# A change to a kernel

A Trainium2 kernel in Tile. Each change is traced through the code before it is run; then its result is given, and at the end why.

## The kernel

This version passes the check below. Parts that the changes do not touch are left out, as marked.

~~~python
from contextlib import ExitStack
from functools import partial
import concourse.bass as bass
import concourse.tile as tile
from concourse import mybir
from concourse._compat import with_exitstack
F32 = mybir.dt.float32
AF = mybir.ActivationFunctionType
ALU = mybir.AluOpType
AX = mybir.AxisListType
PSUM = bass.MemoryType.PSUM
P = 128
KT = 2
TB = 512
NCH = TB // P
TA = 256
NCA = TA // P
EPS = 1e-5
C_ID, C_CAUS, C_MEAN, C_NH, C_HM, C_HM2, C_WIN, C_END = 0, 128, 256, 384, 512, 520, 536, 792
V_C = 0
V_A = 4
VA = {"bq": 0, "bk": 2, "bo": 4, "g1": 6, "b1": 8, "g2": 10, "b2": 12, "bf1": 14, "bf2": 22}
VA_N = 24
V_F = V_A + 3 * VA_N
VF = {"lg": 0, "lb": 2, "b1a": 4, "b1g": 10, "b2": 16}
VF_N = 18
V_END = V_F + 2 * VF_N
HID_CH = [128] * 5 + [42]
@with_exitstack
def block_kernel(ctx: ExitStack, tc: tile.TileContext, t: dict, out: bass.AP):
    nc = tc.nc
    x_in = t["x"]
    B, S, D = x_in.shape
    NB = S // TB
    LA = t["Wq"].shape[0]
    DFF = t["W1"].shape[2]
    NF = DFF // P
    LF = t["wqkv"].shape[0]
    INNER = t["wo"].shape[1]
    HID = t["w2"].shape[1]
    NH = 8
    const = ctx.enter_context(tc.tile_pool(name="const", bufs=1))
    xdram = ctx.enter_context(tc.tile_pool(name="xdram", bufs=1, space=bass.MemoryType.DRAM))
    vec = const.tile([P, V_END], F32, name="vec")
    nc.sync.dma_start(vec, t["vecs"])
    cst = const.tile([P, C_END], F32, name="cst")
# ... lines 47 to 54 left out
    eps_t = const.tile([P, 1], F32, name="eps_t")
    nc.gpsimd.memset(eps_t, EPS)
    eps_d = const.tile([P, 1], F32, name="eps_d")
    nc.gpsimd.memset(eps_d, 16e-6)
    mod = const.tile([P, 6, KT, B], F32, name="mod")
    omt = const.tile([P, LA, 2, 4, 2, 8], F32, name="omt")
    bvb = const.tile([P, LA, D], F32, name="bvb")
    om_rep = const.tile([P, LA, 8], F32, name="om_rep")
# ... lines 63 to 68 left out
    NROW = R_G0 + 4 * B
    nc.scalar.preload_act_table_set("natural_log_exp_and_others")
    WHEN_A = {
# ... lines 72 to 88 left out
    RAMP = [
# ... lines 90 to 102 left out
    SETUP_A = [-0.84, -0.15, 0.15, 0.16, 0.25, 2.8, 3.8, 4.8, 5.3]
    TAIL_A = 49.6
    WHEN = {
# ... lines 106 to 114 left out
    FIRST = [
# ... lines 116 to 120 left out
    TAKES = {"q": ("cosq", "cq"), "k": ("ck", "cosk"), "v": ("cv",)}
    FEED = 0.32
    def parked(name, shape):
        return {
            (b, n): xdram.tile(shape, F32, tag=f"{name}{b}{n}", name=f"{name}{b}{n}")
            for b in range(B)
            for n in range(NB)
        }
    xmid = parked("x", [P, NCH, D])
    hmid = parked("h", [P, KT, TB])
    shared = ctx.enter_context(tc.tile_pool(name="wAF", bufs=1))
    ROOM = 3072
    nt = S // P
    NFH = len(HID_CH)
    def load_attn(l):
        wqkv = shared.tile([P, ROOM], F32, tag="wa0", name="wqkv").rearrange("p (k n) -> p k n", k=KT)
        nc.sync.dma_start(wqkv, t["wqkv"][l].rearrange("(k p) n -> p k n", p=P))
        room = shared.tile([P, ROOM], F32, tag="wb0", name="rsn_wo")
        rsn = room[:, : nt * P].rearrange("p (t i d) -> p t i d", i=2, d=64)
        nc.sync.dma_start(rsn, t["rope_s"])
        room2 = shared.tile([P, ROOM], F32, tag="wa1", name="rc_qks")
# ... lines 142 to 149 left out
    def scale_tables(rc, rsn, qks):
        for hf in range(2):
            nc.gpsimd.tensor_tensor(
                rsn[:, :, :, 32 * hf : 32 * hf + 32],
                rsn[:, :, :, 32 * hf : 32 * hf + 32],
                qks[:, :, 32 * (1 - hf) : 32 * (1 - hf) + 32].unsqueeze(1).to_broadcast([P, nt, 2, 32]),
                ALU.mult,
            )
        nc.vector.tensor_tensor(rc, rc, qks.unsqueeze(1).to_broadcast([P, nt, 2, 64]), ALU.mult)
    AW, GW = HID_CH[0] * (NFH - 1), HID_CH[-1]
    G_AT = 64
    def load_mlp(l):
        W1W = 2 * AW + G_AT + GW
        w1 = shared.tile([P, ROOM], F32, tag="wb1", name="w1")[:, : KT * W1W].rearrange(
            "p (k n) -> p k n", k=KT
        )
        src = t["w1"][l].rearrange("(k p) n -> p k n", p=P)
        nc.gpsimd.memset(w1[:, :, 2 * AW + GW : 2 * AW + G_AT], 0.0)
        for dst, at, w in (
            (0, 0, AW), (AW, HID, AW), (2 * AW, AW, GW), (2 * AW + G_AT, HID + AW, GW)
        ):
            nc.sync.dma_start(w1[:, :, dst : dst + w], src[:, :, at : at + w])
        return w1
    def load_w2(pool, l):
        w2 = pool.tile([P, NFH, D], F32, tag="w2", name="w2")
        nc.sync.dma_start(
            w2[:, : NFH - 1, :], t["w2"][l, :AW, :].rearrange("(k p) n -> p k n", p=P)
        )
        for m in range(KT):
            nc.sync.dma_start(
                w2[G_AT * m : G_AT * m + GW, NFH - 1, m * P : (m + 1) * P],
                t["w2"][l, AW:, m * P : (m + 1) * P],
            )
        return w2
    attn_w, mlp_w, last = {}, {}, []
    psum = ctx.enter_context(tc.tile_pool(name="psum", bufs=1, space=PSUM))
    def bank(name):
        return psum.tile([P, TB], F32, tag="ps", name=name, bufs=8)
    with ExitStack() as c1:
        rp = c1.enter_context(tc.tile_pool(name="rA", bufs=2))
        fp = c1.enter_context(tc.tile_pool(name="featA", bufs=2))
        sp = c1.enter_context(tc.tile_pool(name="smallA", bufs=2))
        hp = c1.enter_context(tc.tile_pool(name="hA", bufs=3))
        work = c1.enter_context(tc.tile_pool(name="workA", bufs=2))
        wp = c1.enter_context(tc.tile_pool(name="wA", bufs=1))
        brow = wp.tile([P, NROW, D], F32, name="brow")
        def load_x(b, n):
            xin = work.tile([P, NCA, D], F32, tag="xin", name="xin", bufs=3)
            nc.sync.dma_start(
                xin, x_in[b, n * TA : (n + 1) * TA, :].rearrange("(c p) d -> p c d", p=P)
            )
            return xin
        wmod = wp.tile([P, ROOM], F32, tag="wa2", name="wmod").rearrange("p (k n) -> p k n", k=KT)
        stage = wp.tile([P, ROOM], F32, tag="wb2", name="stage")
# ... lines 204 to 207 left out
        W = {}
        def load_weights(l, *names):
            pool = shared if l < 2 else wp
            if (0, l) not in W:
                for i, r in enumerate("ab"):
                    W[i, l] = pool.tile([P, ROOM], F32, tag=f"w{r}{l}", name=f"w{r}{l}")
# ... lines 214 to 233 left out
        def staged(*shape):
            n = 1
            for d in shape:
                n *= d
            stage_at[0] += n
            a = stage[:, stage_at[0] - n : stage_at[0]]
            names = "abc"[: len(shape)]
            return a.rearrange(
                f"p ({' '.join(names)}) -> p {' '.join(names)}", **dict(zip(names, shape))
            )
# ... lines 244 to 247 left out
        rows_out = xdram.tile([NROW * KT, P], F32, name="rows_out")
        def col(i, *parts):
            op = parts[2] if len(parts) > 2 else ALU.add
            if len(parts) == 1:
                nc.vector.tensor_copy(cols[:, i, :], parts[0])
            else:
                nc.vector.tensor_tensor(cols[:, i, :], parts[0], parts[1], op)
        def va(l, name):
            o = V_A + l * VA_N + VA[name]
            return vec[:, o : o + KT]
        def spread(lo, hi):
            n = (hi - lo) * KT
            tp = bank("rowtp")[:n, :P]
            nc.tensor.transpose(tp, cols[:, lo:hi, :].rearrange("p a k -> p (a k)"), ident)
            turned_ = turned_cols.pop()[:n]
            nc.scalar.copy(turned_, tp)
            nc.gpsimd.dma_start(rows_out[lo * KT : hi * KT], turned_)
            nc.gpsimd.dma_start(
                brow[:, lo:hi, :].rearrange("p a d -> p (a d)"),
                rows_out[lo * KT : hi * KT].rearrange("a c -> (a c)").partition_broadcast(P),
            )
        def condition(lo, hi, pm):
            for m in range(lo * KT, hi * KT):
                for kt in range(KT):
                    nc.tensor.matmul(
                        pm[:, m * B : (m + 1) * B],
                        wmod[:, kt, m * P : (m + 1) * P],
                        sg[:, kt * B : (kt + 1) * B],
                        start=(kt == 0),
                        stop=(kt == KT - 1),
                    )
        def conditioned(lo, hi, pm):
            nc.vector.tensor_copy(
                mod[:, lo:hi].rearrange("p a k b -> p (a k b)"), pm[:, lo * KT * B : hi * KT * B]
            )
            for i in (1, 4):
                if lo <= i < hi:
                    nc.vector.tensor_scalar(mod[:, i], mod[:, i], 1.0, None, ALU.add)
# ... lines 286 to 302 left out
        def first_norm(normed, turned):
            with tc.manual_schedule(
                engines={getattr(mybir.EngineType, e) for e in ("PE", "DVE", "Activation")}
            ):
# ... lines 307 to 320 left out
                h = hp.tile([P, KT, TA], F32, tag="h", name="h0")
# ... lines 322 to 357 left out
        def norm_steps(got, dn=None):
            def stats(c):
                if c == 0:
                    got["mv"] = work.tile([P, NCA, 2], F32, tag="mv", name="mv", bufs=4)
                bs = work.tile([P, 6], F32, tag="bs", name="bs")
                nc.vector.bn_stats(bs, got["x"][:, c, :])
                nc.vector.bn_aggr(got["mv"][:, c, :], bs)
            def dev():
                rs = got["rs"] = work.tile([P, NCA], F32, tag="rs", name="rs", bufs=4)
                nc.scalar.activation(rs, got["mv"][:, :, 1], AF.Ln, bias=eps_t)
                nc.scalar.activation(rs, rs, AF.Exp, scale=-0.5)
            def norm(c):
                if c == 0:
                    got["dn"] = (
                        work.tile([P, NCA, D], F32, tag="dn", name="dn", bufs=3) if dn is None else dn()
# ... lines 373 to 380 left out
                )
            return partial(stats, 0), partial(stats, 1), dev, partial(norm, 0), partial(norm, 1)
        def normed(src):
            got = {"x": src}
            for f in norm_steps(got):
                f()
            return got["dn"]
        def turned_to_psum(dn):
            tp = bank("ntp").rearrange("p (k c) -> p k c", k=KT)
            for kt in range(KT):
                for c in range(NCA):
                    nc.tensor.transpose(
                        tp[:, kt, c * P : (c + 1) * P], dn[:, c, kt * P : (kt + 1) * P], ident
                    )
            return tp
        def from_psum(tp, dst, gain, bias):
            for kt in range(KT):
                nc.scalar.activation(dst[:, kt, :], tp[:, kt, :], AF.Identity, bias=bias(kt), scale=gain(kt))
        def turned(dn, dst, gain, bias):
            from_psum(turned_to_psum(dn), dst, gain, bias)
        def scaled(dn, gi, bi, plus=None):
            r = work.tile([P, NCA, D], F32, tag="res", name="res", bufs=6)
            add = brow[:, bi, :].unsqueeze(1).to_broadcast([P, NCA, D])
            if plus is not None:
                nc.gpsimd.tensor_tensor(plus, plus, add, ALU.add)
                add = plus
            nc.gpsimd.tensor_tensor(r, dn, brow[:, gi, :].unsqueeze(1).to_broadcast([P, NCA, D]), ALU.mult)
            nc.gpsimd.tensor_tensor(r, r, add, ALU.add)
            return r
        state = {}
        zsum = {}
        zero = rp.tile([P, 1], F32, tag="zero", name="zero", bufs=1)
        nc.gpsimd.memset(zero, 0.0)
        par = rp.tile([P, 2], F32, tag="par", name="par", bufs=1)
        vpads = [
            rp.tile([P, NCA, 8, 4, 16], F32, tag=f"vp{i}", name=f"vp{i}", bufs=1) for i in range(2)
# ... lines 417 to 425 left out
        OPEN = 4
        def favor_layer(k):
# ... lines 428 to 433 left out
            def v(name, i=0):
                return vec[:, va + VA[name] + i : va + VA[name] + i + 1]
            def op(*names):
                def put(f):
                    for i, name in enumerate(names):
                        ops[name] = partial(f, i) if len(names) > 1 else f
                return put
            def both_halves(t):
                return t.rearrange("p (g c) -> p g c", g=KT)
# ... lines 443 to 445 left out
                def _():
                    inp["x"] = early.pop(blk) if blk in early else load_x(b, n)
# ... lines 448 to 450 left out
            if k > 0:
                @op("T2")
                def _():
                    got["tp"] = turned_to_psum(flow[blk]["dn"])
                @op("h")
                def _():
                    h = got["h"] = hp.tile([P, KT, TA], F32, tag="h", name="h")
                    if first:
                        gain, bias = (lambda i: mod[:, 1, i, b : b + 1]), (lambda i: mod[:, 0, i, b : b + 1])
                    else:
                        p_ = V_A + (l - 1) * VA_N
                        gain, bias = (
                            lambda i, o=p_ + VA[w]: vec[:, o + i : o + i + 1] for w in ("g2", "b2")
                        )
                    from_psum(got["tp"], h, gain, bias)
# ... lines 466 to 468 left out
            def _():
                gi, bi = (R_G0 + b, R_B0 + b) if first else (R_G2 + l - 1, R_B2 + l - 1)
                got["hres"] = scaled(flow[blk]["dn"], gi, bi)
            @op("Pq", "Pk")
            def _(i):
                pq = got["pq", i] = both_halves(bank("pq"))
                for g in range(KT):
                    for kt in range(KT):
                        nc.tensor.matmul(
                            pq[:, g, :],
                            W[("Wq", "Wk")[i], l][:, kt, g * P : (g + 1) * P],
                            got["h"][:, kt, :],
                            start=(kt == 0),
                            stop=(kt == KT - 1),
                        )
            def own_rows(hf):
                return slice(64 * hf, 64 * hf + 64), slice(64 - 64 * hf, 128 - 64 * hf)
            @op("xq0", "xq1", "xk0", "xk1")
            def _(j):
                i, hf = divmod(j, 2)
                if hf == 0:
                    got["xs", i] = fp.tile([P, 2, KT, TA], F32, tag="xs", name="xs", bufs=2)
                o = va + VA[("bq", "bk")[i]]
                bias = vec[:, o : o + KT].unsqueeze(2).to_broadcast([P, KT, TA])
                own, _ = own_rows(hf)
                nc.vector.tensor_tensor(got["xs", i][own, hf], got["pq", i][own], bias[own], ALU.add)
            @op("sq0", "sq1", "sk0", "sk1")
            def _(j):
                i, hf = divmod(j, 2)
                own, other = own_rows(hf)
                nc.scalar.activation(got["xs", i][other, hf], got["xs", i][own, hf], AF.Square)
            @op("Pv")
            def _():
                pv = got["pv"] = bank("pv").rearrange("p (c d) -> p c d", c=NCA)
                for c in range(NCA):
                    for kt in range(KT):
                        nc.tensor.matmul(
                            pv[:, c, :],
                            got["h"][:, kt, c * P : (c + 1) * P],
                            W["Wv", l][:, kt, :],
                            start=(kt == 0),
                            stop=(kt == KT - 1),
                        )
            vp = vpads[k % len(vpads)]
            @op("vp0", "vp1")
            def _(c):
                nc.vector.tensor_tensor(
                    vp[:, c, :, 0::3, :],
                    got["pv"][:, c, :].rearrange("p (i q d) -> p i q d", q=2, d=16),
                    bvb[:, l, :].rearrange("p (i q d) -> p i q d", q=2, d=16),
                    ALU.add,
                )
# ... lines 521 to 538 left out
            def _(j):
                ft = got["ft", j] = fp.tile([P, KT, TA], F32, tag=("fq", "fk")[j], name="ft", bufs=2 - j)
                nc.scalar.activation(ft, got["pu", j], AF.Exp)
            @op("qe0", "qe1")
            def _(q):
                if q == 0:
                    got["qe"] = sp.tile([P, KT, 2, TA], F32, tag="qe", name="qe", bufs=1)
                nc.vector.tensor_scalar(
                    got["qe"][:, :, q, :], got["ft", 0], par[:, q : q + 1], None, ALU.mult
                )
            @op("z0", "z1")
            def _(g):
                if g == 0:
                    got["z"] = fp.tile([P, KT, TA], F32, tag="z", name="z", bufs=1)
                zb = zsum.get((b, l))
                nc.vector.tensor_tensor_scan(
                    got["z"][:, g, :],
                    got["ft", 1][:, g, :],
                    zero.to_broadcast([P, TA]),
                    0.0 if zb is None else zb[:, g : g + 1],
                    ALU.add,
                    ALU.add,
                )
            @op("zl")
            def _():
                zsum[b, l] = sp.tile([P, KT], F32, tag=f"z{b}{l}", name="zl")
                nc.gpsimd.tensor_copy(zsum[b, l].unsqueeze(2), got["z"][:, :, TA - 1 : TA])
            @op("zm")
            def _():
                nc.gpsimd.tensor_tensor(got["z"], got["ft", 0], got["z"], ALU.mult)
            @op("K")
            def _():
                tk = got["tk"] = bank("tk").rearrange("p (c g f) -> p c g f", c=NCA, g=KT)
                for c in range(NCA):
                    for g in range(KT):
                        nc.tensor.transpose(tk[:, c, g, :], got["ft", 1][:, g, c * P : (c + 1) * P], ident)
            @op("ktm")
            def _():
                got["ktm"] = fp.tile([P, NCA, KT, P], F32, tag="ktm", name="ktm", bufs=1)
                nc.scalar.copy(got["ktm"], got["tk"])
# ... lines 579 to 595 left out
            def _(j):
                c, i = divmod(j, 4)
                am = got["att", c, i] = sp.tile([P, 2 * KT, P], F32, tag="att", name="att", bufs=10)
                nc.vector.tensor_tensor(
                    am,
                    got["sc", c][i].rearrange("p g q c -> p (g q) c"),
                    caus.unsqueeze(1).to_broadcast([P, 2 * KT, P]),
                    ALU.mult,
                )
            @op("M")
            def _():
                su = got["su"] = bank("su").rearrange("p (c g f) -> p c g f", c=NCA, g=KT)
                for c in range(NCA):
                    for g in range(KT):
                        nc.tensor.matmul(
                            su[:, c, g, :],
                            got["ktm"][:, c, g, :],
                            vp[:, c, 4 * g : 4 * g + 4, 0::3, :],
                            start=True,
                            stop=True,
                        )
            @op("sum")
            def _():
                sm = got["sm"] = sp.tile([P, NCA, KT, P], F32, tag="sum", name="sum", bufs=1)
                nc.vector.tensor_tensor(
                    sm.rearrange("p c g (h d) -> p (c g) h d", h=8),
                    got["su"].rearrange("p c g (h d) -> p (c g) h d", h=8),
                    hmask.unsqueeze(1).unsqueeze(3).to_broadcast([P, NCA * KT, 8, 16]),
                    ALU.mult,
                )
            @op("half")
            def _():
                old = state.get((b, l))
                if old is None:
                    got["states"] = [None, got["sm"][:, 0]]
                else:
                    half = sp.tile([P, KT, P], F32, tag="stm", name="sth")
                    nc.gpsimd.tensor_tensor(half, old, got["sm"][:, 0], ALU.add)
                    got["states"] = [old, half]
            @op("st")
            def _():
                if (b, l) not in state:
                    state[b, l] = sp.tile([P, KT, P], F32, tag=f"st{b}{l}", name="st", bufs=1)
                nc.gpsimd.tensor_tensor(state[b, l], got["states"][1], got["sm"][:, 1], ALU.add)
            @op("D")
            def _():
                den = got["den"] = both_halves(bank("den"))
                for g in range(KT):
                    nc.tensor.matmul(den[:, g, :], nhalf, got["z"][:, g, :], start=True, stop=True)
            @op("r0")
            def _():
                got["rb"] = fp.tile([P, KT, TA], F32, tag="rb", name="rb", bufs=1)
                nc.scalar.activation(got["rb"], got["den"], AF.Ln, bias=eps_d, scale=-2.0)
            @op("r1")
            def _():
                nc.scalar.activation(got["rb"], got["rb"], AF.Exp, scale=-1.0)
# ... lines 652 to 682 left out
            def _():
                got["aT"] = fp.tile([P, KT, TA], F32, tag="aT", name="aT", bufs=1)
                nc.vector.tensor_tensor(got["aT"], got["nd"], got["rb"], ALU.mult)
            @op("O")
            def _():
                po = got["po"] = bank("po").rearrange("p (c d) -> p c d", c=NCA)
                for c in range(NCA):
                    for kt in range(KT):
                        nc.tensor.matmul(
                            po[:, c, :],
                            got["aT"][:, kt, c * P : (c + 1) * P],
                            W["Wo", l][:, kt, :],
                            start=(kt == 0),
                            stop=(kt == KT - 1),
                        )
            mid, end = {}, {}
            def sums(into, name, src):
                def f(c):
                    if c == 0:
                        into["x"] = work.tile([P, NCA, D], F32, tag="s", name=name)
                    nc.vector.tensor_tensor(
                        into["x"][:, c, :], got[src][:, c, :], got["hres"][:, c, :], ALU.add
                    )
                return f
# ... lines 707 to 710 left out
            def _():
                got["tp"] = turned_to_psum(mid["dn"])
            @op("h1")
            def _():
                got["h1"] = hp.tile([P, KT, TA], F32, tag="h1", name="h1", bufs=2)
                from_psum(got["tp"], got["h1"], lambda i: v("g1", i), lambda i: v("b1", i))
            @op("resA")
            def _():
                got["hres"] = scaled(mid["dn"], R_G1 + l, R_B1 + l)
            @op(*(f"f{f}" for f in range(NF)))
            def _(f):
                pf = got["pf", f] = bank("pf")[:, :TA]
                for kt in range(KT):
                    nc.tensor.matmul(
                        pf,
                        W["W1", l][:, kt, f * P : (f + 1) * P],
                        got["h1"][:, kt, :],
                        start=(kt == 0),
                        stop=(kt == KT - 1),
                    )
            @op(*(f"r{f}_" for f in range(NF)))
            def _(f):
                fr = got["fr", f] = work.tile([P, TA], F32, tag="fr", name="fr", bufs=3)
                nc.scalar.activation(fr, got["pf", f], AF.Relu, bias=v("bf1", f))
            @op(*(f"g{f}" for f in range(NF)))
            def _(f):
                if f == 0:
                    got["acc"] = bank("acc").rearrange("p (c d) -> p c d", c=NCA)
                for c in range(NCA):
                    nc.tensor.matmul(
                        got["acc"][:, c, :],
                        got["fr", f][:, c * P : (c + 1) * P],
                        W["W2", l][:, f, :],
                        start=(f == 0 and c == 0),
                        stop=(f == NF - 1),
                        skip_group_check=True,
                    )
# ... lines 748 to 754 left out
            if last_one and not ends:
                x1 = {}
                @op("xl")
                def _():
                    got["xin"] = load_x(b, n)
                @op("x2")
                def _():
                    x1["x"] = scaled(end["dn"], R_GE + b, R_BE + b, got["xin"])
                    at = n * NCA % NCH
                    nc.sync.dma_start(xmid[b, n * TA // TB][:, at : at + NCA, :], x1["x"])
# ... lines 765 to 767 left out
                def _():
                    got["tp3"] = turned_to_psum(x1["dn"])
                @op("hm")
                def _():
                    hm = hp.tile([P, KT, TA], F32, tag="hm", name="hm", bufs=1)
                    from_psum(
                        got["tp3"], hm, lambda i: mod[:, 4, i, b : b + 1], lambda i: mod[:, 3, i, b : b + 1]
                    )
                    at = n * NCA % NCH
                    nc.sync.dma_start(hmid[b, n * TA // TB][:, :, at * P : at * P + TA], hm)
            return ops
        def next_weights():
            attn_w[0] = load_attn(0)
            room = shared.tile([P, ROOM], F32, tag="wb1", name="last")
            for i in range(2):
                last.append(
                    room[:, i * B * NCA * D : (i + 1) * B * NCA * D].rearrange(
                        "p (b c d) -> p b c d", b=B, c=NCA
                    )
                )
            last.append(
                room[:, 2 * B * NCA * D : (2 * B * NCA + 2 * B) * D].rearrange("p (a d) -> p a d", d=D)
            )
# ... lines 791 to 797 left out
            )
        steps = []
        for k in range(len(blocks) * LA):
            for name, f in favor_layer(k).items():
                steps.append((k + WHEN_A[name] + (RAMP[k].get(name, 0.0) if k < len(RAMP) else 0.0), k, f))
        setup = rest_of_setup()
        steps += [(w, 0, partial(next, setup)) for w in SETUP_A]
        steps.append((len(blocks) * LA - 2.0, 0, next_weights))
        steps.append((len(blocks) * LA + 0.5, 0, lambda: scale_tables(*attn_w[0][1:4])))
        steps.sort(key=lambda e: e[:2])
        every = [getattr(mybir.EngineType, e) for e in ("PE", "DVE", "Activation", "Pool")]
        with tc.issue_after(last_first):
            for engines, lo, hi in ((every, -9.0, TAIL_A), (every[:1], TAIL_A, 99.0)):
                with tc.manual_schedule(engines=set(engines)):
                    for w, _, f in steps:
                        if lo <= w < hi:
                            f()
    with ExitStack() as c2:
        NS = 2 * B * NB
        work = c2.enter_context(tc.tile_pool(name="workF", bufs=8))
        vp_ = c2.enter_context(tc.tile_pool(name="valF", bufs=5))
        strms = [
            c2.enter_context(tc.tile_pool(name=f"strm{i}", bufs=k)) for i, k in enumerate((NB, NS - NB))
        ]
        wp = c2.enter_context(tc.tile_pool(name="wF", bufs=1))
        ap_ = c2.enter_context(tc.tile_pool(name="attF", bufs=2))
        turns = [0]
        def stream_tile(name):
            k = int(turns[0] % NS >= NB)
            turns[0] += 1
            return strms[k].tile([P, 2 * TB + 2], F32, tag="s", name=name)
        def new_stream(b, n, before):
            s = stream_tile(f"s_{b}_{n}")
            if before is None:
                nc.gpsimd.memset(s[:, TB : TB + 1], 0.0)
            else:
                nc.gpsimd.tensor_copy(s[:, TB : TB + 1], before[:, 2 * TB : 2 * TB + 1])
            return s
        def rows(s):
            return [s[:, :TB], s[:, TB + 1 : 2 * TB + 1]]
        entry = {}
        def load_stream(b, n):
            s = entry[b, n] = stream_tile(f"s_{b}_{n}")
            own = slice(0, TB if n < NB - 1 else TB - TA)
            if n == 0:
                nc.gpsimd.memset(s[:, TB : TB + 1], 0.0)
            else:
                nc.sync.dma_start(s[:, TB : TB + 1], hmid[b, n - 1][:, 1, TB - 1 :])
            for kt in range(KT):
                nc.sync.dma_start(rows(s)[kt][:, own], hmid[b, n][:, kt, own])
        load_stream(0, 0)
        win_r = wp.tile([P, 2 * P], F32, name="win_r")
        def turn_mask():
            for i in range(2):
                nc.gpsimd.tensor_copy(win_r[:, i * P : (i + 1) * P], win[:, (1 - i) * P : (2 - i) * P])
# ... lines 853 to 856 left out
        kT = ap_.tile([P, NH // 2, 4, P], F32, name="kT", bufs=1)
        def v(l, name, i=0, rows_=P):
            o = V_F + l * VF_N + VF[name] + i
            return vec[:rows_, o : o + 1]
        def load_mlp_late(l):
            mlp_w[l] = load_mlp(l)
            w2s[l] = load_w2(wp, l)
        def attn_tile(l, b, n, c):
# ... lines 865 to 876 left out
            def op(*names):
                def put(f):
                    for i, name in enumerate(names):
                        ops[name] = (lambda i=i: f(i)) if len(names) > 1 else f
                return put
            def stream():
                return streams[l][b, n]
            def halves(t):
                return (
                    t.rearrange("p (k c) -> p k c", k=KT)[:, :, cs],
                    t[:, : 2 * TB].rearrange("p (k c) -> p k c", k=KT)[:, :, cs],
                )
            def new(name, shape, tag=None, **kw_):
                got[name] = ap_.tile(shape, F32, tag=tag or name, name=name, **kw_)
                return got[name]
            def big(name, shape):
                got[name] = work.tile(shape, F32, tag="w4", name=name)
                return got[name]
            @op("q", "k", "v")
            def _(i):
                s, wqkv = stream(), attn_w[l][0]
                pq = got["pq", i] = bank("pqkv")
                for kt in range(KT):
                    nc.tensor.matmul(
                        pq,
                        s[:, kt * TB + c * P : kt * TB + (c + 1) * P],
                        wqkv[:, kt, i * INNER : (i + 1) * INNER],
                        start=(kt == 0),
                        stop=(kt == KT - 1),
                    )
            @op("cosq", "cosk")
            def _(i):
                if i == 0:
                    big("qk", [P, 2, NH, 64])
                nc.vector.tensor_tensor(
                    got["qk"][:, i],
                    got["pq", i].rearrange("p (h d) -> p h d", d=64),
                    attn_w[l][1][:, ti, i].unsqueeze(1).to_broadcast([P, NH, 64]),
                    ALU.mult,
                )
            @op("cq", "ck")
            def _(i):
                if i == 0:
                    big("raw", [P, 2, NH, 64])
                nc.scalar.copy(got["raw"][:, i].rearrange("p h d -> p (h d)"), got["pq", i])
            @op("cv")
            def _():
                vt = vp_.tile([P, INNER], F32, tag="v", name="v")
                nc.scalar.copy(vt, got["pq", 2])
                vals[l, b, ti] = vt
            @op("sq")
            def _():
                sq = big("sq", [P, 2 * NH, 64])
                nc.scalar.activation(sq, got["raw"].rearrange("p i h d -> p (i h) d"), AF.Square)
            @op("rot")
            def _():
                rot, rsn = big("rot", [P, 2, NH, 64]), attn_w[l][2]
                for hf in range(2):
                    lo, hi = 32 * hf, 32 * (1 - hf)
                    nc.gpsimd.tensor_tensor(
                        rot[:, :, :, lo : lo + 32],
                        got["raw"][:, :, :, hi : hi + 32],
                        rsn[:, ti, :, lo : lo + 32].unsqueeze(2).to_broadcast([P, 2, NH, 32]),
                        ALU.mult,
                    )
            @op("red")
            def _():
                ss = got["ss"] = vp_.tile([P, 2 * NH], F32, tag="ss", name="ss", bufs=2)
                nc.vector.tensor_reduce(ss, got["sq"], AX.X, ALU.add)
                nc.vector.tensor_scalar(ss, ss, 1e-24, None, ALU.max)
            @op("ln")
            def _():
                rn = got["rn"] = bank("rn")[:, : 2 * NH]
                nc.scalar.activation(got["ss"], got["ss"], AF.Ln)
                nc.scalar.activation(rn, got["ss"], AF.Exp, scale=-0.5)
            @op("add")
            def _():
                nc.gpsimd.tensor_tensor(got["qk"], got["qk"], got["rot"], ALU.add)
            @op("nrm")
            def _():
                qk3 = got["qk"].rearrange("p i h d -> p (i h) d")
                nc.vector.tensor_tensor(
                    qk3, qk3, got["rn"].unsqueeze(2).to_broadcast([P, 2 * NH, 64]), ALU.mult
                )
            @op("tp")
            def _():
                for i in range(2):
                    tp = got["tp", i] = bank("tp").rearrange("p (k c) -> p k c", c=P)
                    flat = got["qk"][:, i].rearrange("p h d -> p (h d)")
                    for pr in range(NH // 2):
                        nc.tensor.transpose(tp[:, pr, :], flat[:, pr * P : (pr + 1) * P], ident)
            @op("qT")
            def _():
                nc.scalar.copy(new("qT", [P, NH // 2, P]), got["tp", 0])
            @op("kT")
            def _():
                nc.vector.tensor_copy(kT[:, :, at, :], got["tp", 1])
# ... lines 974 to 1005 left out
            def of(name, hg):
                return got[name][:, 4 * hg : 4 * hg + 4]
            @op("ng0", "ng1")
            def _(hg):
                nc.vector.tensor_scalar(of("mx", hg), of("mx", hg), -1.0, None, ALU.mult)
            @op("ex0", "ex1")
            def _(hg):
                if hg == 0:
                    new("sum", [P, NH])
                pm = got["pm", hg]
                for hd in range(4):
                    nc.scalar.activation(
                        pm[:, hd, :],
                        pm[:, hd, :],
                        AF.Exp,
                        bias=of("mx", hg)[:, hd : hd + 1],
                        accum_out=of("sum", hg)[:, hd : hd + 1],
                    )
            @op("rc0", "rc1")
            def _(hg):
                nc.vector.reciprocal(of("sum", hg), of("sum", hg))
            @op("nm0", "nm1")
            def _(hg):
                pm = got["pm", hg]
                nc.gpsimd.tensor_tensor(
                    pm, pm, of("sum", hg).unsqueeze(2).to_broadcast([P, 4, kw]), ALU.mult
                )
            @op("p0", "p1")
            def _(hg):
                for pr in range(2 * hg, 2 * hg + 2):
                    tp = bank("ptp")[:, : 2 * nj * P].rearrange("p (u j c) -> p u j c", u=2, j=nj)
                    got["ptp", pr] = tp
                    for u in range(2):
                        for j in range(nj):
                            nc.tensor.transpose(
                                tp[:, u, j, :],
                                got["pm", hg][:, 2 * (pr % 2) + u, j * P : (j + 1) * P],
                                ident,
                            )
            def take(pr):
                got["pT", pr] = ap_.tile([P, 2, nj, P], F32, tag="pT", name="pT", bufs=4)
                (nc.vector.tensor_copy if pr % 2 else nc.scalar.copy)(got["pT", pr], got["ptp", pr])
            @op("pa0", "pa1")
            def _(hg):
                take(2 * hg)
            @op("pb0", "pb1")
            def _(hg):
                take(2 * hg + 1)
# ... lines 1054 to 1069 left out
            def _():
                nc.vector.tensor_copy(new("oT", [P, NH // 2, P]), got["av"])
            @op("po")
            def _():
                po = got["po"] = bank("po2")[:, : KT * P].rearrange("p (m c) -> p m c", m=KT)
                wo = attn_w[l][4]
                for m in range(KT):
                    for k in range(INNER // P):
                        nc.tensor.matmul(
                            po[:, m, :],
                            wo[:, k, m * P : (m + 1) * P],
                            got["oT"][:, k, :],
                            start=(k == 0),
                            stop=(k == INNER // P - 1),
                        )
            @op("y")
            def _():
                mid = mids[l]
                if c == 0:
                    mid[b, n] = new_stream(b, n, mid.get((b, n - 1)))
                y, s = halves(mid[b, n])[0], halves(stream())[0]
                nc.vector.tensor_tensor(y, got["po"], s, ALU.add)
            def both(a):
                t = got["both"] = ap_.tile([P, P], F32, tag="both", name="both")
                nc.gpsimd.tensor_tensor(t, a[:, 0, :], a[:, 1, :], ALU.add)
            def mean_of(name):
                m = got[name] = bank(name)[:, :P]
                nc.tensor.matmul(m, mean_w, got["both"], start=True, stop=True)
            def wide(m):
                return m.unsqueeze(1).to_broadcast([P, KT, P])
            @op("b0")
            def _():
                both(halves(mids[l][b, n])[1])
            @op("me")
            def _():
                mean_of("mean")
            @op("d")
            def _():
                d = new("d", [P, KT, P])
                nc.vector.tensor_tensor(d, halves(mids[l][b, n])[1], wide(got["mean"]), ALU.subtract)
            @op("sqq")
            def _():
                nc.scalar.activation(new("sqq", [P, KT, P]), got["d"], AF.Square)
            @op("b1")
            def _():
                both(got["sqq"])
            @op("va")
            def _():
                mean_of("var")
            @op("r")
            def _():
                rs = new("rs", [P, P])
                if (b, ti) == (B - 1, nt - 1):
                    nc.scalar.preload_act_table_set("natural_log_exp_and_others")
                nc.scalar.activation(rs, got["var"], AF.Ln, bias=eps_t)
                nc.scalar.activation(got["var"], rs, AF.Exp, scale=-0.5)
            @op("dm")
            def _():
                nc.vector.tensor_tensor(halves(stream())[1], got["d"], wide(got["var"]), ALU.mult)
            @op("i")
            def _():
                if c == NCH - 1:
                    for kt in range(KT):
                        h = stream()[:, kt * TB : (kt + 1) * TB]
                        nc.scalar.activation(
                            h, h, AF.Identity, bias=v(l, "lb", kt), scale=v(l, "lg", kt)
                        )
            return ops
        def finish_block(l, b, n, acc):
            y = mids[l][b, n]
            last = l == LF - 1
            if not last:
                nxt = streams[l + 1]
                z = new_stream(b, n, nxt.get((b, n - 1)))
                zr = rows(z)
                nxt[b, n] = z
            else:
                z = work.tile([P, KT, TB], F32, tag="w4", name="z")
                zr = [z[:, 0, :], z[:, 1, :]]
            parts = 2 if last and (b, n) == (B - 1, NB - 1) else 1
            if last:
                xt = work.tile([P, NCH, D], F32, tag="w4", name="xl")
                nc.sync.dma_start(xt, xmid[b, n])
            for i in range(parts):
                cs = slice(i * TB // parts, (i + 1) * TB // parts)
                for m in range(KT):
                    nc.vector.scalar_tensor_tensor(
                        zr[m][:, cs], acc[m][:, cs], v(l, "b2", m), rows(y)[m][:, cs], ALU.add, ALU.add
                    )
                if last:
                    for m in range(KT):
                        nc.scalar.activation(
                            zr[m][:, cs], zr[m][:, cs], AF.Identity, scale=mod[:, 5, m, b : b + 1]
                        )
            if last:
                return zr, xt, parts
        def write_block(b, n, zr, xt, parts):
            res = work.tile([P, NCH, D], F32, tag="w4", name="res")
            for c2_ in range(NCH // 2):
                tp = bank("ztp").rearrange("p (u d) -> p u d", u=2)
                for u in range(2):
                    c = 2 * c2_ + u
                    for m in range(KT):
                        nc.tensor.transpose(
                            tp[:, u, m * P : (m + 1) * P], zr[m][:, c * P : (c + 1) * P], ident
                        )
                half = slice(2 * c2_, 2 * c2_ + 2)
                nc.vector.tensor_tensor(res[:, half, :], tp, xt[:, half, :], ALU.add)
                if parts > 1:
                    (nc.sync, nc.scalar)[c2_].dma_start(
                        out[b, n * TB + c2_ * TA : n * TB + (c2_ + 1) * TA, :].rearrange(
                            "(c p) d -> p c d", p=P
                        ),
                        res[:, half, :],
                    )
            if parts == 1:
                nc.sync.dma_start(
                    out[b, n * TB : (n + 1) * TB, :].rearrange("(c p) d -> p c d", p=P), res
                )
        def mlp(l, apart, leave):
            tiles = [(b, n, f) for b in range(B) for n in range(NB) for f in range(NFH)]
            ge, ready = {}, None
            w1, w2 = mlp_w[l], w2s[l]
            for i, (b, n, f) in enumerate(tiles):
                if l + 1 < LF and i == NFH:
                    attn_w[l + 1] = load_attn(l + 1)
                if l + 1 < LF and i == 3 * NFH:
                    scale_tables(*attn_w[l + 1][1:4])
                hb, w = streams[l][b, n], HID_CH[f]
                pg = bank("pg")
                if f < NFH - 1:
                    pa = bank("pa")
                    parts = ((pg, AW + f * P, P), (pa, f * P, P))
                    gate = pg
                else:
                    pa = pg
                    parts = ((pg, 2 * AW, G_AT + GW),)
                    gate = pg[G_AT : G_AT + w, :]
                for pt, off, m in parts:
                    for kt in range(KT):
                        nc.tensor.matmul(
                            pt[:m, :],
                            w1[:, kt, off : off + m],
                            hb[:, kt * TB : (kt + 1) * TB],
                            start=(kt == 0),
                            stop=(kt == KT - 1),
                        )
                def gated():
                    ge[i] = ap_.tile([P, TB], F32, tag="ge", name="ge", bufs=3)
                    nc.scalar.activation(ge[i][:w, :], gate, AF.Gelu, bias=v(l, "b1g", f, w))
                    nc.vector.scalar_tensor_tensor(
                        ge[i][:w, :], pa[:w, :], v(l, "b1a", f, w), ge[i][:w, :], ALU.add, ALU.mult
                    )
                    if f == NFH - 1:
                        nc.vector.tensor_copy(ge[i][G_AT : G_AT + w, :], ge[i][:w, :])
                if i not in apart:
                    gated()
                if ready:
                    write_block(*ready)
                    ready = None
                if i > 0:
                    ready = second(l, i - 1, tiles[i - 1], ge.pop(i - 1), w2)
                if i in apart:
                    yield
                    gated()
                if i in leave:
                    nc.scalar.preload_act_table_set("natural_log_exp_and_others")
                yield
            ready = second(l, len(tiles) - 1, tiles[-1], ge.pop(len(tiles) - 1), w2)
            if ready:
                yield
                write_block(*ready)
        accs = [None]
        def second(l, i, tile_, g, w2):
            b, n, f = tile_
            w = HID_CH[f]
            if f == 0:
                accs[0] = [bank("acc") for _ in range(KT)]
            acc = accs[0]
            for m in range(KT):
                rs_ = slice(G_AT * m, G_AT * m + w) if f == NFH - 1 else slice(0, w)
                nc.tensor.matmul(
                    acc[m],
                    w2[rs_, f, m * P : (m + 1) * P],
                    g[rs_, :],
                    start=(f == 0),
                    stop=(f == NFH - 1),
                )
            if f == NFH - 1:
                done = finish_block(l, b, n, acc)
                return done and (b, n, *done)
        def last_sum(b, i):
            dn, x, rows_ = last[0][:, b], last[1][:, b], last[2]
            if i == 0:
                nc.gpsimd.tensor_tensor(
                    x, x, rows_[:, B + b].unsqueeze(1).to_broadcast([P, NCA, D]), ALU.add
                )
            elif i == 1:
                nc.gpsimd.tensor_tensor(
                    dn, dn, rows_[:, b].unsqueeze(1).to_broadcast([P, NCA, D]), ALU.mult
                )
            else:
                nc.gpsimd.tensor_tensor(x, x, dn, ALU.add)
                nc.sync.dma_start(xmid[b, NB - 1][:, NCH - NCA :, :], x)
        last_mv = {}
        def last_stats(b, c):
            if c == 0:
                last_mv[b] = vp_.tile([P, 3, NCA], F32, tag="lastmv", name="lastmv", bufs=2)
            bs = vp_.tile([P, 6], F32, tag="lastbs", name="lastbs", bufs=2)
            nc.vector.bn_stats(bs, last[1][:, b, c, :])
            nc.vector.bn_aggr(last_mv[b][:, :2, c], bs)
        def last_dev(b):
            rs = last_mv[b][:, 2, :]
            nc.scalar.activation(rs, last_mv[b][:, 1, :], AF.Ln, bias=eps_t)
            nc.scalar.activation(rs, rs, AF.Exp, scale=-0.5)
        def last_norm(b, c):
            m = last_mv[b][:, :, c : c + 1]
            nc.vector.tensor_scalar(
                last[0][:, b, c, :], last[1][:, b, c, :], m[:, 0], m[:, 2], ALU.subtract, ALU.mult
            )
        last_tp = {}
        def last_turn(b):
            tp = last_tp[b] = bank("ntp").rearrange("p (k c) -> p k c", k=KT)
            for kt in range(KT):
                for c in range(NCA):
                    nc.tensor.transpose(
                        tp[:, kt, c * P : (c + 1) * P],
                        last[0][:, b, c, kt * P : (kt + 1) * P],
                        ident,
                    )
        def last_tokens(b, kt):
            nc.scalar.activation(
                rows(entry[b, NB - 1])[kt][:, TB - TA :],
                last_tp[b][:, kt, :],
                AF.Identity,
                bias=mod[:, 3, kt, b : b + 1],
                scale=mod[:, 4, kt, b : b + 1],
            )
        steps, start = [], 0.0
        NT, NM = B * nt, B * NB * NFH
        for l in range(LF):
            for i in range(NT):
                ops = attn_tile(l, i // nt, i % nt // NCH, i % NCH)
                when = dict(WHEN)
                for k, shift in FIRST[i].items() if l == 0 and i < len(FIRST) else ():
                    for k2 in (k, *TAKES.get(k, ())):
                        when[k2] += shift
                steps += [(start + i + when[k], l, i, f) for k, f in ops.items()]
                if i == 3 * NCH:
                    steps.append((start + i, l, i, partial(load_mlp_late, l)))
            if l == 0:
                for b in range(B):
                    steps += [
                        (start + 3 + 3 * b + w, l, b, partial(f, b, *a))
                        for w, f, *a in (
                            (0.0, last_sum, 0), (0.46, last_sum, 1), (0.96, last_sum, 2),
                            (1.5, last_stats, 0), (2.05, last_stats, 1), (2.3, last_dev),
                            (2.5, last_norm, 0), (3.05, last_norm, 1), (3.41, last_turn),
                            (3.42, last_tokens, 0), (3.6, last_tokens, 1),
                        )
                    ]
                steps.append((start + 2.0, l, 0, turn_mask))
                blocks = [(b, n) for b in range(B) for n in range(NB)][1:]
                steps += [(start + 1.1, l, i, partial(load_stream, *blk)) for i, blk in enumerate(blocks)]
            at = start + NT
            into = [0.33, 0.62, 1.15, 1.3, 1.62, 1.76, 2.1, 2.2, 2.4, 2.5]
            out_of = [0.35, 0.41, 0.7, 0.79, 1.1, 1.2, 1.7, 1.8, 2.0, 2.0]
            if l + 1 == LF:
                out_of = [FEED, 2 * FEED]
            n_in, n_out = len(into) // 2, len(out_of) // 2 - 1
            whens = [at + w for w in into]
            whens += [whens[-1] + FEED * (i + 1) for i in range(NM - n_in - n_out)]
            start = whens[-1]
            whens += [start + w for w in out_of]
            feed = mlp(
                l,
                {*range(n_in), *range(NM - n_out, NM)},
                {0, 2, *((NM - 4, NM - 2, NM - 1) if n_out else ())},
            )
            steps += [(w, l, NT, partial(next, feed, None)) for w in whens]
        with tc.manual_schedule(
            engines={getattr(mybir.EngineType, e) for e in ("PE", "DVE", "Activation", "Pool")}
        ):
            for *_, f in sorted(steps, key=lambda e: e[:3]):
                f()
_PLAIN = {
    "x": "L0_attn_x",
    "Wq": "L0_attn_Wq",
    "Wk": "L0_attn_Wk",
    "Wv": "L0_attn_Wv",
    "Wo": "L0_attn_Wo",
    "W1": "L0_attn_W1",
    "W2": "L0_attn_W2",
    "bv": "L0_attn_bv",
    "omega": "L0_attn_omega",
    "wmod": "L0_wmod",
    "wqkv": "L0_ffn_wqkv",
    "wo": "L0_ffn_wo",
    "w1": "L0_ffn_w1",
    "w2": "L0_ffn_w2",
    "q_scale": "L0_ffn_q_scale",
    "k_scale": "L0_ffn_k_scale",
}
def _consts():
    import numpy as np
    c = np.zeros((P, C_END), np.float32)
    p, i = np.arange(P)[:, None], np.arange(P)[None, :]
    c[:, C_ID : C_ID + P] = p == i
    c[:, C_CAUS : C_CAUS + P] = p <= i
    c[:, C_MEAN : C_MEAN + P] = 1.0 / 256.0
    c[:, C_NH : C_NH + P] = np.where(p // 16 == i // 16, -0.5, 0.0)
    c[:, C_HM : C_HM + 8] = p // 16 == np.arange(8)[None, :]
    hs = np.arange(16)[None, :]
    c[:, C_HM2 : C_HM2 + 16] = np.where(p // 16 == hs // 2, np.where(hs % 2 == 0, 1.0, -1.0), 0.0)
    c[:, C_WIN : C_WIN + P] = np.where(i >= p, 0.0, -1e30)
    c[:, C_WIN + P : C_WIN + 2 * P] = np.where(i <= p, 0.0, -1e30)
    return c
def _rope(S, dh=64, window=128):
    import numpy as np
    f = np.float32
    half = np.arange(0, dh, 2, dtype=f)
    inv = f(1.0) / np.power(f(10000.0), half / f(dh))
    pos = np.arange(S, dtype=f)
    fr = pos[:, None] * inv[None, :]
    fr = np.concatenate([fr, fr], -1)
    base = (half + f(0.4 * dh)) / f(1.4 * dh)
    power = (pos - f(S // 2)) / f(window // 2)
    scale = np.power(base[None, :], power[:, None])
    scale = np.concatenate([scale, scale], -1)
    sgn = np.where(np.arange(dh) < dh // 2, f(-1.0), f(1.0))
    out = []
    for v in (np.cos(fr), np.sin(fr) * sgn):
        qk = np.stack([v * scale * f(8.0), v / scale], 1).astype(f)
        out.append(np.ascontiguousarray(qk.reshape(S // P, P, 2, dh).transpose(1, 0, 2, 3)))
    return out
def _vecs(inp):
    import numpy as np
    v = np.zeros((P, V_END), np.float32)
    def put(col, a, width=P):
        for k in range(0, len(a), width):
            part = a[k : k + width]
            v[: len(part), col + k // width] = part
    c = inp["L0_c"]
    for kt in range(KT):
        for b in range(c.shape[0]):
            v[:, V_C + kt * c.shape[0] + b] = c[b, kt * P : (kt + 1) * P]
    names = {
        "bq": "bq", "bk": "bk", "bo": "bo", "g1": "ln1_g", "b1": "ln1_b",
        "g2": "ln2_g", "b2": "ln2_b", "bf1": "bf1", "bf2": "bf2",
    }
    for l in range(3):
        for n, src in names.items():
            put(V_A + l * VA_N + VA[n], inp["L0_attn_" + src][l])
    for l in range(2):
        o = V_F + l * VF_N
        put(o + VF["lg"], inp["L0_ffn_ln_g"][l])
        put(o + VF["lb"], inp["L0_ffn_ln_b"][l])
        b1 = inp["L0_ffn_b1"][l]
        hid = len(b1) // 2
        put(o + VF["b1a"], b1[:hid], HID_CH[0])
        put(o + VF["b1g"], b1[hid:], HID_CH[0])
        put(o + VF["b2"], inp["L0_ffn_b2"][l])
    return v
def kernel(**inputs):
    import numpy as np
    import concourse.bacc as bacc
    from concourse.bass_utils import run_bass_kernel_spmd
    inp = {k: np.asarray(v) for k, v in inputs.items()}
    arrays = {k: np.ascontiguousarray(inp[n]) for k, n in _PLAIN.items()}
    arrays["consts"] = _consts()
    arrays["vecs"] = _vecs(inp)
    arrays["rope_c"], arrays["rope_s"] = _rope(inp["L0_attn_x"].shape[1])
    nc = bacc.Bacc("TRN2", target_bir_lowering=False, num_devices=1)
    args = {
        k: nc.dram_tensor(f"in_{k}_dram", a.shape, mybir.dt.from_np(a.dtype), kind="ExternalInput").ap()
        for k, a in arrays.items()
    }
    shape = inp["L0_attn_x"].shape
    out = nc.dram_tensor("out_0_dram", shape, F32, kind="ExternalOutput").ap()
    with tile.TileContext(nc) as tc:
        block_kernel(tc, args, out)
    r = run_bass_kernel_spmd(nc, [{f"in_{k}_dram": a for k, a in arrays.items()}], core_ids=[0])
    return r.results[0]["out_0_dram"]
~~~

## The check

Each version is built for the chip and then run in the instruction-level simulator with its race detector on. The run must end, and the outputs must be finite and agree with the reference within bounds. A version can fail by a data race, a semaphore race, a deadlock, NaN or inf, wrong values, a read of memory that it has not written, or a refusal by the build. The simulator fills memory that was never written with NaN and refuses most reads of bytes that still belong to an earlier tile. Tile gives a tile its slot at its first write; tiles of one tag take their slots in the order in which the code first writes them, while other ready work may be reordered; a deadlock over slots is found when the kernel is built.

## Change 1, to the kernel above

~~~diff
--- before.py
+++ after.py
@@ -1320,7 +1320,7 @@
             if l == 0:
                 for b in range(B):
                     steps += [
-                        (start + 3 + 3 * b + w, l, b, partial(f, b, *a))
+                        (start + 6 + 3 * b + w, l, b, partial(f, b, *a))
                         for w, f, *a in (
                             (0.0, last_sum, 0), (0.46, last_sum, 1), (0.96, last_sum, 2),
                             (1.5, last_stats, 0), (2.05, last_stats, 1), (2.3, last_dev),
@@ -1328,7 +1328,7 @@
                             (3.42, last_tokens, 0), (3.6, last_tokens, 1),
                         )
                     ]
-                steps.append((start + 2.0, l, 0, turn_mask))
+                steps.append((start + 4.2, l, 0, turn_mask))
                 blocks = [(b, n) for b in range(B) for n in range(NB)][1:]
                 steps += [(start + 1.1, l, i, partial(load_stream, *blk)) for i, blk in enumerate(blocks)]
             at = start + NT
~~~

### Trace

1. Hunk one: the `last_*` steps move from `start + 3 + 3*b + w` to `start + 6 + 3*b + w`. They touch `last` (pool `shared`, tag `wb1`), PSUM bank `ntp`, `last_mv`, `xmid` and `entry[b, NB-1]`. Hunk two: `turn_mask`, the two Pool copies writing `win_r`, moves from 2.0 to 4.2. No shape, tag or index changes.

2. Sizes. `last` takes `(2*B*NCA + 2*B)*D` = 1536·B floats of `ROOM` = 3072, so B is at most 2. `TAIL_A = 49.6`, next to steps at `len(blocks)*LA + 0.5`, suggests 16 blocks times 3 layers. That gives B=2, S=2048, nt=16, NB=4. The tables agree: `rsn` needs nt·P = 2048 floats, which with 1024 for `wo` makes 3072. B=2 and S=2048 are inferred, as shapes are not printed.

3. New times in layer 0, with start = 0. For b=0: sums at 6.0, 6.46, 6.96; stats 7.5, 8.05; dev 8.3; norm 8.5, 9.05; turn 9.41; tokens 9.42, 9.6. For b=1: sums 9.0, 9.46, 9.96; stats 10.5, 11.05; dev 11.3; norm 11.5, 12.05; turn 12.41; tokens 12.42, 12.6. The old b=1 chain ended at 9.6.

4. Do the tokens still arrive before q, k and v read them? `last_tokens` fills the last 256 columns of block n=3, read by tiles 14 and 15 for b=0 and tiles 30 and 31 for b=1. Writes at 9.6 and 12.6 precede base times 14 and 30. Under the inferred shapes this closes; the exact `WHEN["q"]` is left out.

5. Is `xmid[b, NB-1]` complete before its reader? The DMA in `last_sum` now goes at 6.96 and 9.96. The reader is `nc.sync.dma_start(xt, xmid[b, n])` in `finish_block` under `if last`, in the MLP of the final layer. Tile tracks that dependency, so the delay is harmless.

6. Does `win_r` precede its first reader? The mask op falls in lines 974 to 1005, left out, and `WHEN` is left out too. If a reversed mask is first needed by tile 2, its mask op must come later than 4.2, meaning more than 2.2 after that tile's base. The printed lines leave this open, a possible read of unwritten bytes.

7. Who else wants slot `wb1`? `shared` has `bufs=1`. `load_mlp` takes `shared.tile([P, ROOM], F32, tag="wb1", name="w1")`, and its first write is `nc.gpsimd.memset(w1[:, :, 2 * AW + GW : 2 * AW + G_AT], 0.0)`. It runs from `if i == 3 * NCH`, that is i=12 at time 12.0. Four DMAs into `w1` follow.

8. Which accesses to `last` come after 12.0? Before the change none: b=1 norms stood at 8.5 and 9.05, and turn at 9.41. Now `last_norm(1, 1)` at 12.05 reads `last[1]` and writes `last[0]`, and `last_turn(1)` at 12.41 reads `last[0]` on TensorE. All three views belong to the one tile `room` named "last". `sorted(steps, key=lambda e: e[:3])` therefore emits the `w1` memset before both.

9. Can the slot be handed over? The release of "last" depends on all its accessors, including the transposes at 12.41. The memset needs that release. Could the other engines simply run ahead while Pool waits? The steps are under `tc.manual_schedule` for PE, DVE, Activation and Pool, so Pool's `rot`, `add`, `nm0`, `nm1`, `b0` and `b1` ordered after 12.0 stay behind the memset. PE work consumes results of these Pool steps: `tp` reads `qk` after `add`, `p0` reads `pm` after `nm0`, and `me` reads `both`. With one tile per unit of time and several tiles in flight, a Pool result made and used inside 12.0 to 12.41 is likely, though exact `WHEN` values are unseen. Then memset waits for PE's `last_turn(1)`, PE waits for Pool, and Pool is behind memset.

10. Could it become stale data instead? That would need `w1` to take the slot while "last" is live; the release rule blocks that, leaving a wait that cannot end. ScalarE's `last_tokens` reads only PSUM and adds no claim on the slot.

11. Weighing: the order inversion over the single `wb1` slot is certain from the printed numbers when B=2, and slot deadlocks are found at build, ahead of any simulated read of `win_r`. The late mask ranks second, as only possible. The forecast is a deadlock between the `w1` memset and the last accesses to "last".

Verdict before the run: it deadlocks (chance of passing: 6 in 100).

### Result

The version deadlocked.

~~~text
DeadlockException: Deadlock detected!
Tile wqkv_19266 (needed by I-19267, InstDMACopy from kernel.py::137) is waiting for a slot of tag 'wa0' of pool 'wAF' (bufs=1); all of that tag's slots are held by wqkv_13448.
Tile rsn_wo_19268 (needed by I-19269, InstDMACopy from kernel.py::140) is waiting for a slot of tag 'wb0' of pool 'wAF' (bufs=1); all of that tag's slots are held by rsn_wo_13450.
Tile rc_qks_19270 (needed by I-19271, InstDMACopy from kernel.py::143) is waiting for a slot of tag 'wa1' of pool 'wAF' (bufs=1); all of that tag's slots are held by rc_qks_13452.
Tile w2_21389 (needed by I-21390, InstDMACopy from kernel.py::175) is waiting for a slot of tag 'w2' (without tag= or offset=, a tile's tag is its name) of pool 'wF' (bufs=1); all of that tag's slots are held by w2_15865.
Tile w1_15859 (needed by I-15860, InstMemset from kernel.py::167) is waiting for a slot of tag 'wb1' of pool 'wAF' (bufs=1); all of that tag's slots are held by last_13457.
If the tiles on a line above must be live at the same time, raise bufs= for their tag or give some of them another tag.
  line 1449, in kernel: with tile.TileContext(nc) as tc:
~~~

## Trying a fix

Steps 7 to 9 found it: `w1_15859`, needed by memset I-15860 at 12.0, wants the sole `wb1` slot held by `last_13457`, still used at 12.05 and 12.41. Placing `load_mlp_late` after 12.41 keeps the delayed chain; undoing the `last_*` delay is unnecessary.

~~~diff
--- before.py
+++ after.py
@@ -1317,5 +1317,5 @@
                 steps += [(start + i + when[k], l, i, f) for k, f in ops.items()]
                 if i == 3 * NCH:
-                    steps.append((start + i, l, i, partial(load_mlp_late, l)))
+                    steps.append((start + i + 0.5, l, i, partial(load_mlp_late, l)))
             if l == 0:
                 for b in range(B):
~~~

The memset now comes at 12.5, after `last_turn(1)` at 12.41, so every Pool result needed before that turn is ahead of it. The MLP first uses `w1` at 16.33, and `w2` moves with it safely. The other waiting tiles belong to later layer work. The main risk is `turn_mask` at 4.2: if a left-out op reads `win_r` earlier, unwritten bytes appear. That op is unseen, so the risk stays considerable. Chance of passing: 71 in 100.

The patched version passed the check.

The run confirms that ordering the load after 12.41 suffices and that `turn_mask` at 4.2 passes; the version was not run on a chip. The patch cures the fault. It gives up 0.5 of the weight load's lead, in both layers though layer 0 alone needs it. "first uses `w1` at 16.33" is false: `NT = B * nt` is 32 under step 2's shapes, hence 32.33. The turn keeps a margin of 0.09.

## Why change 1 failed

A slot passes on only after every accessor of the old tile, and `manual_schedule` keeps Pool's later work behind a Pool write that waits for the slot. Before the change the last accessor of "last" stood at 9.41, well ahead of the load at 12.0, so the `bufs=1` slot was free when `w1` claimed it. Likely, DVE or PE needs a Pool result from behind the memset before it reaches the late norm or transposes; the message does not name that pair.

On a chip. The build stops while the instructions are being ordered, so no program exists and nothing reaches a chip.

The trace in hindsight. Steps 7 to 9 decided it. One step is false in a side remark: step 10, "reads only PSUM". `last_tokens` also reads `mod[:, 3, ...]` and `mod[:, 4, ...]` from SBUF; it still makes no claim on "last". Step 2 inferred B=2 and S=2048; step 9's link from PE back to Pool rested on the left-out `WHEN` values and stays likely. Step 6's doubt about `win_r` is settled: the patched version keeps `turn_mask` at `start + 4.2` and passes, so it has no such fault under this check.

To carry over. When steps in a hand-ordered schedule are delayed, compare the last access to each tile with the first write of the tile that takes its slot (with `bufs=1`, the next tile of its tag), for the last batch index too.
